# A change to a kernel

A Trainium2 kernel in raw Bass. Each change is traced through the code before it is run; then its result is given, and at the end why.

## The inputs

From the reference program:

~~~python
kernel_name = 'mk_xattn_ffn_d2_seqx_r8_9e25c6'
~~~

The reference program's inputs, by name, type and shape:

~~~text
x: float32 [4, 256, 128]
ctx_768: float32 [4, 256, 96]
L0_xattn_Wq: float32 [128, 128]
L0_xattn_bq: float32 [128]
L0_xattn_Wk: float32 [96, 128]
L0_xattn_bk: float32 [128]
L0_xattn_Wv: float32 [96, 128]
L0_xattn_bv: float32 [128]
L0_ffn_gate_w: float32 [64, 128]
L0_ffn_gate_b: float32 [64]
L0_ffn_w1: float32 [64, 88, 128]
L0_ffn_w2: float32 [64, 128, 88]
L0_ffn_w3: float32 [64, 88, 128]
L0_ffn_ws1: float32 [176, 128]
L0_ffn_ws2: float32 [128, 176]
L0_ffn_ws3: float32 [176, 128]
L1_xattn_Wq: float32 [128, 128]
L1_xattn_bq: float32 [128]
L1_xattn_Wk: float32 [128, 96]
L1_xattn_bk: float32 [128]
L1_xattn_Wv: float32 [128, 96]
L1_xattn_bv: float32 [128]
L1_xattn_Wo: float32 [128, 128]
L1_xattn_bo: float32 [128]
L1_ffn_Wr: float32 [128, 8]
L1_ffn_W1: float32 [8, 128, 512]
L1_ffn_b1: float32 [8, 512]
L1_ffn_W2: float32 [8, 512, 128]
L1_ffn_b2: float32 [8, 128]
~~~

## The kernel

This version passes the check below. Parts that the changes do not touch are left out, as marked.

~~~python
from contextlib import ExitStack
import concourse.bass as bass
from concourse import mybir
F32 = mybir.dt.float32
F32R = mybir.dt.float32r
BF16 = mybir.dt.bfloat16
F16 = mybir.dt.float16
I32 = mybir.dt.int32
U32 = mybir.dt.uint32
ALU = mybir.AluOpType
ACT = mybir.ActivationFunctionType
X = mybir.AxisListType.X
P = 128
T = 1024
NC = T // P
NB = 4
TB = T // NB
KV = 256
CD = 96
EPS = 1e-5
E0, K0, CAP0, I0 = 64, 6, 64, 88
SI = 2 * I0
GE = 8
NG = E0 // GE
GS = GE * CAP0
NPAIR = GS // P
NH, HD = 16, 8
PARTS_Q = (0, 1, 2, 0, 1, 2, 0, 1)
PARTS_K = (0, 0, 0, 1, 1, 1, 2, 2)
NCOMB = len(PARTS_Q)
KROWS = NCOMB * HD
VW = HD + 1
RING0 = 3
WCOLS = GE * (SI + P)
NPROB = 8
LAG = 17
TAIL_AT = {"transposes": 22, "division": 22, "normed transposes": 24, "normed copy": 24,
           "output": 26, "residual": 26}
TAIL_STEP = 6
TAIL_LAST = {6: dict(zip(TAIL_AT, (65, 65, 66, 66, 67, 67))),
             7: dict(zip(TAIL_AT, (66, 66, 67, 67, 68, 68)))}
NORMED_BANK = [7] * 7 + [4]
STATISTICS, NORMALISE, NORM_T, NORMED, OPERANDS = (48, 68), (49, 70), (54, 70), (54, 70), (54, 71)
ROUTER_LOGITS, ROUTER_SUB, ROUTER_EXP, ROUTER_CHOICES = (56, 72), (56, 72), (57, 73), (58, 73)
ROUTER_RANKS, ROUTER_WEIGHTS, ROUTER_T, ROUTER_WT = (60, 74), (60, 75), (63, 76), (63, 76)
ROUTER_BANK, ROUTER_BANK_T, SUM_BANK = (1, 7), (0, 7), (7, 1, 2)
LAST_CHUNKS = ((0, 4), (4, 2), (6, 2))
TILE0 = NB * NH
QS = [(0, 0), (1, 0), (0, 1), (1, 1)] + [(e, h2) for e in range(2, 8) for h2 in range(2)]
def rows_at(q):
    return min(4 * q + 5, 62)
SCALE1 = 1.0 / float(HD) ** 0.5
SLOTS = LAG + 64 + 64 + 2
E1, F1 = 8, 512
RING1 = 3
CAP1 = int(T * 1.25 / E1)
NF = F1 // P
A_WQ0, A_WQ1, A_WO1, A_GATE, A_WS1, A_WS3, A_WR, A_END = 0, 128, 256, 384, 448, 624, 800, 808
B_BQ0, B_BQ1, B_B1, B_B2, B_END = 0, 1, 2, 34, 42
def view(ap, *dims):
    return bass.AP(ap.tensor, ap.offset, [list(ap.ap[0])] + [list(d) for d in dims])
def build(nc, x_in, ctx_in, packa_in, packc_in, bias_in, gateb_in, bo_in, ws2_in, w13_in, w2_in,
          ew1_in, ew2_in, out):
    with ExitStack() as ctx:
        def sb(name, shape, dt=F32):
            return ctx.enter_context(nc.sbuf_tensor(name, shape, dt))
        def sem(name):
            return ctx.enter_context(nc.semaphore(name))
        def sems(name, n):
            return [sem(f"{name}{i}") for i in range(n)]
        bank = [ctx.enter_context(nc.psum_tensor(f"bank{i}", [P, 512], F32)) for i in range(8)]
        ident = sb("ident", [P, P])
        identb = sb("identb", [P, P], BF16)
        tri = sb("tri", [P, P], BF16)
        ones = sb("ones", [P, P], BF16)
        iota_i = sb("iota_i", [P, E0], I32)
        iota_e = sb("iota_e", [P, E0])
        iota_s = sb("iota_s", [P, CAP0], BF16)
# ... lines 79 to 95 left out
        xnT = sb("xnT", [P, T])
        big = sb("big", [P, NH * T // 2])
        pbuf = sb("pbuf", [P, 2, NC * GS], BF16)
        work = pbuf[:, :, :].rearrange("p a n -> p (a n)").bitcast(F32)
# ... lines 100 to 117 left out
        NW = 5
# ... lines 119 to 121 left out
        SH_BANKS = [(6, 5), (0, 1), (6, 5), (0, 1)]
        GATE_BANK = [4, 7]
        def w13(e):
            at = (e // GE) % RING0 * WCOLS + (e % GE) * SI
            return big[:, at:at + SI]
        def w2(e):
            at = (e // GE) % RING0 * WCOLS + GE * SI + (e % GE) * P
            return big[0:I0, at:at + P]
        xb = ctxT[:, :].rearrange("p (a s) -> p a s", a=2)
        PTs = [splits[:, :, :], frbuf[:, 1024:1024 + NPAIR * T].rearrange("p (j t) -> p j t", j=NPAIR)]
        NS = 4
        wslot = sb("wslot", [P, NS, NPAIR])
        slot_token = sb("slot_token", [P, NS, NPAIR], U32)
        token_f = sb("token_f", [P, NS, NPAIR])
        token_i = sb("token_i", [P, NC, 2], I32)
        xg = sb("xg", [P, 2, NPAIR, P])
        sil, gv = sb("sil", [P, NPAIR, I0]), sb("gv", [P, NPAIR, I0])
        gT = sb("gT", [I0, NPAIR, P])
        yh = frbuf[:, 0:512].rearrange("p (j d) -> p j d", j=NPAIR)
        yl = frbuf[:, 512:1024].rearrange("p (j d) -> p j d", j=NPAIR)
        ks = sb("ks", [P, NH, T], BF16)
        qs = big[:, :].bitcast(BF16).rearrange("p (b h t) -> p b h t", b=NB, h=NH)
        parts = sb("parts", [P, 3, T], BF16)
        vaug = sb("vaug", [P, NC, NH, VW])
        nm1, nmr, rden = (score[:, :, :].rearrange("p c e -> p (c e)")[:, i * P:(i + 1) * P]
                          .rearrange("p (c h) -> p c h", c=NC) for i in range(3))
        nmp = sb("nmp", [P, NC, 2, 3, NH // 2], BF16)
        nmT = [xg[0:24, i, :, :].rearrange("p j d -> p (j d)").bitcast(BF16) for i in range(2)]
        prob1 = work.rearrange("p (r n) -> p r n", r=NPROB)
# ... lines 151 to 155 left out
        NA = 3
        acth = frbuf[:, 2 * T:2 * T + NA * 512].rearrange("p (r n) -> p r n", r=NA)
        actl = frbuf[:, 2 * T + NA * 512:2 * T + 2 * NA * 512].rearrange("p (r n) -> p r n", r=NA)
        accT = qbuf
        wbc = vbuf[:, :, :].rearrange("p c d -> p (c d)").rearrange("p (a t) -> p a t", a=2)
        ywt = kbuf[:, :].rearrange("p (a t) -> p a t", a=2)
        rp, rtop, ridxf, wtok, wres = (
            sres[:, :, :].rearrange("p c e -> p (c e)")[:, i * NC * E1:(i + 1) * NC * E1]
            .rearrange("p (c e) -> p c e", c=NC) for i in range(5))
        ridx = sb("ridx", [P, NC, 8], U32)
        roh = sb("roh", [P, NC, 2, E1], BF16)
        rkeep = sres[:, :, :].rearrange("p c e -> p (c e)")[:, 5 * NC * E1:7 * NC * E1].rearrange(
            "p (c k e) -> p c k e", c=NC, k=2)
        rtv, rsum = sb("rtv", [P, NC, 2]), sb("rsum", [P, NC])
        wparts = sb("wparts", [P, NC, 3, E1], BF16)
        wT = biased[0:3 * E1, :, :].rearrange("p c e -> p (c e)")[:, 0:512].bitcast(BF16)
        xn_dram = nc.dram_tensor("normalised", [T, P], F32, kind="Internal").ap()
        kscratch = nc.dram_tensor("k_parts", [3, P, T], BF16, kind="Internal").ap()
        qscratch = nc.dram_tensor("q_parts", [NB, 3, P, TB], BF16, kind="Internal").ap()
        ld_x, ld_ctx, ld_packa, ld_packc, ld_small = (
            sems("ld_x", 2), sem("ld_ctx"), sem("ld_packa"), sem("ld_packc"), sem("ld_small"))
        ld_w0, ld_w1 = sems("ld_w0_", NG), sems("ld_w1_", E1)
        c_row, c_all, c_iota = sem("c_row"), sem("c_all"), sem("c_iota")
        dve_step, pool_step = sem("dve_step"), sem("pool_step")
        ln_var, ln_rstd, ln_out, ln_tps, ln_tsb = (
            sem("ln_var"), sem("ln_rstd"), sem("ln_out"), sem("ln_tps"), sem("ln_tsb"))
        k0_ps, k0_sb, v0_ps, v0_sb = sem("k0_ps"), sem("k0_sb"), sem("v0_ps"), sem("v0_sb")
        k1_ps, k1_hi, k1_res, k1_mid, k1_lo = (
            sem("k1_ps"), sem("k1_hi"), sem("k1_res"), sem("k1_mid"), sem("k1_lo"))
        v1_ps, v1_sb, kd_out, ks_in = sem("v1_ps"), sem("v1_sb"), sem("kd_out"), sem("ks_in")
        q0_ps, q0_sb, s0_ps, m0_sb, p0_sb = (
            sem("q0_ps"), sem("q0_sb"), sem("s0_ps"), sem("m0_sb"), sem("p0_sb"))
        t0_ps, t0_sb, o0_ps, x1_sb = sem("t0_ps"), sem("t0_sb"), sem("o0_ps"), sem("x1_sb")
# ... lines 189 to 195 left out
        a_step = sem("a_step")
        xn_out, e_xg = sem("xn_out"), sems("e_xg", NG)
        e_H, e_sil, e_gv, e_gTp, e_gT = (
            sem("e_H"), sem("e_sil"), sem("e_gv"), sem("e_gTp"), sem("e_gT"))
        e_Y, e_yh, e_yl, e_comb = sem("e_Y"), sem("e_yh"), sem("e_yl"), sem("e_comb")
        z_sb, z_T, x2_sb = sem("z_sb"), sem("z_T"), sem("x2_sb")
        q1_ps, q1_f, q1_hi, q1_res, q1_mid, q1_lo = (
            sem("q1_ps"), sem("q1_f"), sem("q1_hi"), sem("q1_res"), sem("q1_mid"), sem("q1_lo"))
        qd_out, qs_in, nm_in = sems("qd_out", NB), sems("qs_in", NB), sems("nm_in", 2 * NB)
        a_zero, a_S, a_max, a_nmp, a_nmTp, a_nmT, a_ST, a_exp = (
            sem("a_zero"), sem("a_S"), sem("a_max"), sem("a_nmp"), sem("a_nmTp"), sem("a_nmT"),
# ... lines 207 to 217 left out
        def half(h2):
            return slice(h2 * 512, h2 * 512 + 512)
        def chunk(c):
            return slice(c * P, (c + 1) * P)
        def batch(b):
            return slice(b * TB, (b + 1) * TB)
        LN_CHUNKS = ([range(0, 4), range(4, 8)] * 2 + [range(2 * b, 2 * b + 2) for b in range(NB)]
                     + [range(0, 4), range(4, 8)])
        LN_BANK = [0, 1, 2, 3, 4, 5, 4, 5, 0, 7]
        Z_BANK = [2, 3, 0, 1]
        def ln_before(step):
            return max([s + 1 for s in range(step) if set(LN_CHUNKS[s]) & set(LN_CHUNKS[step])],
                       default=0)
        NT = 2 * E1 * NF
        def query_rest(b):
            return (ra, rb)[b // 2][:, b % 2 * TB:(b % 2 + 1) * TB]
        def shared_silu(i):
            return silu_sh[:, i // 2, i % 2, :]
        def tail_chunk(step, e):
            for c in range(NC):
                if TAIL_LAST[c][step] == e if c in TAIL_LAST else (
                        NH * (c // 2) + TAIL_AT[step] + TAIL_STEP * (c % 2) == e):
                    return c
            return None
# ... lines 242 to 244 left out
        def _(sp):
            def group_weights(g):
                at = g % RING0 * WCOLS
                es = slice(g * GE, (g + 1) * GE)
                sp.dma_start(big[:, at:at + GE * SI].rearrange("p (e i) -> p e i", e=GE),
                             w13_in[:, es, :]).then_inc(ld_w0[g], 16)
                sp.dma_start(big[0:I0, at + GE * SI:at + WCOLS].rearrange("p (e d) -> p e d", e=GE),
                             w2_in[:, es, :]).then_inc(ld_w0[g], 16)
            def expert_weights(e):
                sp.dma_start(ew[:, e % RING1, 0, :], ew1_in[:, e, :]).then_inc(ld_w1[e], 16)
                sp.dma_start(ew[:, e % RING1, 1, :].rearrange("p (f d) -> p f d", f=NF),
                             ew2_in[:, e, :, :]).then_inc(ld_w1[e], 16)
            for h2 in range(2):
                sp.dma_start(x[:, 4 * h2:4 * h2 + 4, :],
                             x_in.rearrange("(c p) d -> p c d", p=P)[:, 4 * h2:4 * h2 + 4, :]
                             ).then_inc(ld_x[h2], 16)
            sp.dma_start(packa[:, :], packa_in).then_inc(ld_packa, 16)
            sp.dma_start(biases[:, :], bias_in).then_inc(ld_small, 16)
            sp.dma_start(gateb[:, :], gateb_in.to_broadcast([P, E0])).then_inc(ld_small, 16)
            sp.dma_start(bo[:, :], bo_in.to_broadcast([P, P])).then_inc(ld_small, 16)
            sp.dma_start(ws2[:, :, :], ws2_in).then_inc(ld_small, 16)
            for g in range(RING0):
                group_weights(g)
            sp.wait_ge(k1_hi, 2)
            sp.wait_ge(k1_mid, 2)
            sp.wait_ge(k1_lo, 2)
            sp.dma_start(kscratch.rearrange("j p t -> p j t"), parts[:, :, :]).then_inc(kd_out, 16)
            sp.wait_ge(kd_out, 16)
            def keys_stacked(i):
                sp.dma_start(ks[i * HD:(i + 1) * HD, :, :],
                             kscratch[PARTS_K[i]].rearrange("(d h) t -> d h t", d=HD)
                             ).then_inc(ks_in, 16)
            sp.wait_ge(xn_out, 32)
            for i in range(NCOMB):
                keys_stacked(i)
            for g in range(RING0, NG):
                sp.wait_ge(e_Y, g - RING0 + 1)
                group_weights(g)
            sp.wait_ge(sh_sb, 4)
            for e in range(2):
                expert_weights(e)
            sp.wait_ge(e_PTv, NG)
            sp.wait_ge(e_PTa, NG)
            expert_weights(2)
            def queries_stacked(b):
                sp.wait_ge(q1_hi, b + 1)
                sp.wait_ge(q1_mid, b + 1)
                sp.dma_start(qscratch[b, 0:2].rearrange("j p t -> p j t"),
                             parts[:, 0:2, batch(b)]).then_inc(qd_out[b], 16)
                sp.wait_ge(q1_lo, b + 1)
                sp.dma_start(qscratch[b, 2], parts[:, 2, batch(b)]).then_inc(qd_out[b], 16)
                sp.wait_ge(qd_out[b], 32)
                rows = qscratch[b].rearrange("j (d h) t -> (j d) h t", d=HD)
                for i in range(0, NCOMB, 3):
                    n = min(3, NCOMB - i)
                    sp.dma_start(qs[i * HD:(i + n) * HD, b, :, :], rows[0:n * HD]
                                 ).then_inc(qs_in[b], 16)
            def maxima_stacked(k):
                b, hs8 = k // 2, slice(k % 2 * 8, k % 2 * 8 + 8)
                sp.wait_ge(a_nmT, k + 1)
                for part in range(3):
                    sp.dma_start(qs[KROWS + part:KROWS + part + 1, b, hs8, :],
                                 nmT[k % 2][part * 8:(part + 1) * 8, batch(b)]
                                 ).then_inc(nm_in[k], 16)
            queries_stacked(0)
            queries_stacked(1)
            sp.wait_ge(c_all, 1 + NB)
            for k in range(2 * NB):
                maxima_stacked(k)
                if k < 2:
                    queries_stacked(2 + k)
            for e in range(RING1, E1):
                sp.wait_ge(f_w2, e - RING1 + 1)
                expert_weights(e)
            for i, (c, n) in enumerate(LAST_CHUNKS):
                sp.wait_ge(x4_sb, i + 1)
                sp.dma_start(out.rearrange("(c p) d -> p c d", p=P)[:, c:c + n, :],
                             x[:, c:c + n, :]).then_inc(st_out, 16)
            sp.wait_ge(st_out, 16 * len(LAST_CHUNKS))
        @block.gpsimd
        def _(pool):
            steps = [0]
            def chained(ins):
                steps[0] += 1
                ins.then_inc(pool_step, 1)
                pool.wait_ge(pool_step, steps[0])
# ... lines 331 to 335 left out
            pool.memset(identb[:, :], 0.0)
            chained(pool.memset(ones[:, :], 1.0))
            chained(pool.memset(selw[:, :, :], 0.0))
            pool.affine_select(out=ident[:, :], in_=ident[:, :], compare_op=ALU.not_equal, fill=1.0,
                               base=0, pattern=[[-1, P]], channel_multiplier=1)
            pool.affine_select(out=identb[:, :], in_=identb[:, :], compare_op=ALU.not_equal,
                               fill=1.0, base=0, pattern=[[-1, P]], channel_multiplier=1)
            pool.affine_select(out=tri[:, :], in_=ones[:, :], compare_op=ALU.is_ge, fill=0.0,
                               base=0, pattern=[[1, P]], channel_multiplier=-1)
            chained(pool.iota(iota_i[:, :], pattern=[[1, E0]], base=0, channel_multiplier=0))
            chained(pool.tensor_copy(iota_e[:, :], iota_i[:, :]))
            pool.tensor_scalar(iota_s[:, :], iota_e[:, :], 1.0, None, ALU.add).then_inc(c_all, 1)
            def power(step):
                n = len(LN_CHUNKS[step])
                cs = slice(LN_CHUNKS[step][0], LN_CHUNKS[step][0] + n)
                pool.wait_ge(ln_var, step + 1)
                if ln_before(step):
                    pool.wait_ge(ln_out, ln_before(step))
                pool.tensor_tensor(out=rstd[:, cs], in0=veps[:, cs], in1=mhalf[:, 0:n],
                                   op=ALU.pow).then_inc(ln_rstd, 1)
# ... lines 356 to 359 left out
            chained(pool.iota(token_i[:, :, 1], pattern=[[0, NC]], base=0, channel_multiplier=1))
            row_i = xg[:, :, :, :].rearrange("p a j d -> p (a j d)").bitcast(I32)
            chained(pool.iota(row_i, pattern=[[1, T]], base=0, channel_multiplier=0))
            pool.tensor_copy(iota_t, row_i).then_inc(c_iota, 1)
            pool.wait_ge(c_iota, 1)
            chained(pool.tensor_copy(sparts[:, :, :, 3:5],
                                     view(token_i[:, 0, 0:1], (2, NC), (0, E0), (1, 2))))
            for part in range(3):
                chained(pool.affine_select(
                    out=selw[:, :, :], in_=selw[:, :, :], compare_op=ALU.not_equal, fill=1.0,
                    base=-E1 * part, pattern=[[-1, E1], [0, P]], channel_multiplier=1))
            for h2 in range(2):
                pool.wait_ge(k1_res, h2 + 1)
                pool.tensor_copy(parts[:, 1, half(h2)], (ra, rb)[h2][:, :]).then_inc(k1_mid, 1)
            pool.wait_ge(k1_mid, 2)
            chained(pool.memset(ks[KROWS:P, :, :].bitcast(F32), 0.0))
            power(2)
            power(3)
            pool.wait_ge(ln_rstd, 4)
            for h2 in range(2):
                cs = slice(4 * h2, 4 * h2 + 4)
                pool.wait_ge(g_score, h2 + 1)
                chained(pool.tensor_copy(sparts[:, cs, :, 0], score[:, cs, :]))
                chained(pool.tensor_tensor(out=sres[:, cs, :], in0=score[:, cs, :],
                                           in1=sparts[:, cs, :, 0], op=ALU.subtract))
                chained(pool.tensor_copy(sparts[:, cs, :, 1], sres[:, cs, :]))
                pool.tensor_tensor(out=sparts[:, cs, :, 2], in0=sres[:, cs, :],
                                   in1=sparts[:, cs, :, 1], op=ALU.subtract).then_inc(g_parts, 1)
            pool.wait_ge(g_parts, 2)
            pool.wait_ge(xn_out, 32)
            for g in range(NG):
                pool.wait_ge(e_id, g + 1)
                if g >= 2:
                    pool.wait_ge(e_xgT, g - 1)
                for j in range(NPAIR):
                    pool.indirect_dma_start(
                        out=xg[:, g % 2, j, :], out_offset=None, in_=xn_dram,
                        in_offset=bass.IndirectOffsetOnAxis(
                            ap=slot_token[:, g % NS, j:j + 1], axis=0)).then_inc(e_xg[g], 16)
            ones_pair = 0x3F803F80
            chained(pool.memset(ks[KROWS:KROWS + 3, :, :].bitcast(I32), ones_pair))
            def query_zeros(b):
                n = NH * TB // 2
                pool.memset(big[KROWS:P, b * n:(b + 1) * n], 0.0).then_inc(c_all, 1)
            pool.wait_ge(e_Y, NG - 2)
            query_zeros(3)
            pool.wait_ge(e_Y, NG)
            for b in range(3):
                query_zeros(b)
            pool.wait_ge(c_all, 1 + NB)
            for step in range(4, 8):
                power(step)
            pool.wait_ge(ln_out, 8)
            pool.wait_ge(ld_small, 64)
            pool.tensor_tensor(out=x[:, :, :], in0=x[:, :, :], in1=view(bo[:, :], (0, NC), (1, P)),
                               op=ALU.add).then_inc(x2_sb, 1)
            def maxima_parts(k):
                cs, h8 = slice(2 * (k // 2), 2 * (k // 2) + 2), slice(k % 2 * 8, k % 2 * 8 + 8)
                pool.wait_ge(a_max, 8 * (k + 1))
                chained(pool.tensor_copy(nmp[:, cs, k % 2, 0, :], nm1[:, cs, h8]))
                chained(pool.tensor_tensor(out=nmr[:, cs, h8], in0=nm1[:, cs, h8],
                                           in1=nmp[:, cs, k % 2, 0, :], op=ALU.subtract))
                chained(pool.tensor_copy(nmp[:, cs, k % 2, 1, :], nmr[:, cs, h8]))
                pool.tensor_tensor(out=nmp[:, cs, k % 2, 2, :], in0=nmr[:, cs, h8],
                                   in1=nmp[:, cs, k % 2, 1, :],
                                   op=ALU.subtract).then_inc(a_nmp, 1)
            def split_weights(e, i):
                high, low, done, split = ((w1h, w1l, f_H, f_w1), (w2h, w2l, f_Y, f_w2))[i]
                pool.wait_ge(ld_w1[e], 32)
                if e >= 2:
                    pool.wait_ge(done, NF * (1 + max(QS.index((e - 2, h2)) for h2 in range(2))))
                chained(pool.tensor_copy(high[:, e % 2, :], ew[:, e % RING1, i, :]))
                pool.tensor_tensor(out=low[:, e % 2, :], in0=ew[:, e % RING1, i, :],
                                   in1=high[:, e % 2, :].bitcast(F32),
                                   op=ALU.subtract).then_inc(split, 1)
            pool.wait_ge(e_comb, NG - 1 + NB)
            for k in range(2 * NB):
                maxima_parts(k)
# ... lines 438 to 445 left out
        def _(a):
# ... lines 447 to 449 left out
            def normalised_rows(h2):
                a.wait_ge(ln_out, 3 + h2)
                a.dma_start(xn_dram.rearrange("(c p) d -> p c d", p=P)[:, 4 * h2:4 * h2 + 4, :],
                            xn[:, 4 * h2:4 * h2 + 4, :]).then_inc(xn_out, 16)
# ... lines 454 to 460 left out
            def first_keys1(h2):
                a.wait_ge(k1_ps, h2 + 1)
                a.copy(parts[:, 0, half(h2)], bank[h2][:, :]).then_inc(k1_hi, 1)
            def values1(h2):
                a.wait_ge(v1_ps, h2 + 1)
                for c in range(4):
                    ins = a.copy(vaug[:, 4 * h2 + c, :, 0:HD],
                                 bank[2 + h2][:, chunk(c)].rearrange("p (h d) -> p h d", h=NH))
                ins.then_inc(v1_sb, 1)
            def norm_transposed(step):
                a.wait_ge(ln_tps, step + 1)
                at, n = LN_CHUNKS[step][0] * P, len(LN_CHUNKS[step]) * P
                a.copy(xnT[:, at:at + n], bank[LN_BANK[step]][:, 0:n]).then_inc(ln_tsb, 1)
            norm_transposed(0)
            norm_transposed(1)
            def exp0(c):
                a.wait_ge(m0_sb, c + 1)
                a.activation(prob0[:, c, :], bank[4 + c % 2][:, 0:KV], ACT.Exp,
                             bias=nm0[:, c:c + 1], accum_out=sum0[:, c:c + 1]).then_inc(p0_sb, 1)
# ... lines 480 to 492 left out
            def shared_activation(i):
                a.wait_ge(sh_ps, i + 1)
                a.activation(shared_silu(i), bank[SH_BANKS[i][0]][0:I0, :], ACT.Silu
                             ).then_inc(sh_sil, 1)
            a.wait_ge(c_all, 1)
            a.copy(vaug[:, :, :, HD:HD + 1],
                   ones[:, :].rearrange("p (c h o) -> p c h o", c=NC, h=NH)).then_inc(v1_sb, 1)
            for h2 in range(2):
                if h2 == 1:
# ... lines 502 to 509 left out
            def gathered(g):
                a.wait_ge(e_xgT, g + 1)
                if g >= 2:
                    a.wait_ge(e_H, 2 * (g - 1))
                a.copy(xb[:, g % 2, :], bank[3][:, :]).then_inc(e_xb, 1)
            def last_onehot(g):
                a.wait_ge(e_id, g + 1)
                if g >= 2:
                    a.wait_ge(e_comb, g - 1)
                a.activation(xnT[:, :], iota_t, ACT.Abs, bias=token_f[:, g % NS, 3:4], scale=-1.0
                             ).then_inc(a_step, 1)
                a.wait_ge(a_step, g + 1)
                a.activation(PTs[g % 2][:, 3, :], xnT[:, :], ACT.Relu, bias=1.0, scale=-1.0
                             ).then_inc(e_PTa, 1)
# ... lines 524 to 526 left out
            for g in range(NG):
# ... lines 528 to 538 left out
                if g + 1 < NG:
                    gathered(g + 1)
                    last_onehot(g + 1)
                a.wait_ge(e_Y, g + 1)
                a.copy(yh, bank[7][:, :].rearrange("p (j d) -> p j d", j=NPAIR)).then_inc(e_yh, 1)
            for b in range(NB):
                a.wait_ge(e_comb, NG + b)
                a.copy(xnT[:, batch(b)], bank[b % 2][:, b // 2 * TB:(b // 2 + 1) * TB]
                       ).then_inc(z_sb, 1)
            def query_parts(b):
                a.wait_ge(q1_f, b + 1)
                a.copy(parts[:, 0, batch(b)], qf[:, batch(b)]).then_inc(q1_hi, 1)
                a.wait_ge(q1_res, b + 1)
                a.copy(parts[:, 1, batch(b)], query_rest(b)).then_inc(q1_mid, 1)
            a.wait_ge(kd_out, 16)
            a.wait_ge(z_T, 1)
            norm_transposed(4)
# ... lines 556 to 621 left out
        def _(pe):
            def mm(out_, lhsT, rhs, start=True, stop=True):
                return pe.matmul(out_, lhsT, rhs, start=start, stop=stop, skip_group_check=True)
# ... lines 625 to 627 left out
            ctxr = ctxT[0:CD + 1, :]
            def context_keys(first, w, done):
                for h2 in range(2):
                    mm(bank[first + h2][:, :], packc[:, w, :], ctxr[:, half(h2)]).then_inc(done, 1)
            def context_values(first, w, done, chunks=range(NC)):
                for c in chunks:
                    ins = mm(bank[first + c // 4][:, chunk(c % 4)], ctxr[:, chunk(c)],
                             packc[:, w, :])
                    if c % 4 == 3:
                        ins.then_inc(done, 1)
            context_keys(0, 0, k0_ps)
            context_values(2, 1, v0_ps)
            def norm_transposes(step):
                pe.wait_ge(ln_out, step + 1)
                if step in (2, 3):
                    pe.wait_ge(v1_sb, step - 1)
                if step == 8:
                    pe.wait_ge(a_max, NB * NH)
                for i, c in enumerate(LN_CHUNKS[step]):
                    ins = pe.transpose(bank[LN_BANK[step]][:, chunk(i)], xn[:, c, :], ident[:, :])
                ins.then_inc(ln_tps, 1)
            pe.wait_ge(c_all, 1)
            pe.wait_ge(k0_sb, 2)
            norm_transposes(0)
# ... lines 652 to 658 left out
            def scores0(c):
                if c % 4 == 0:
                    pe.wait_ge(q0_sb, c // 4 + 1)
                if c >= 2:
                    pe.wait_ge(p0_sb, c - 1)
                mm(bank[4 + c % 2][:, 0:KV], q0T[:, chunk(c)], k0T[:, batch(c // 2)]
                   ).then_inc(s0_ps, 1)
            def values0(c):
                pe.wait_ge(t0_sb, c + 1)
                if c >= 2:
                    pe.wait_ge(x1_sb, c - 1)
                else:
                    pe.wait_ge(k1_res, c + 1)
                b = c // 2
                mm(bank[c % 2][:, 0:P], probT0[:, c, 0:P], v0[:, 2 * b, :], stop=False)
                mm(bank[c % 2][:, 0:P], probT0[:, c, P:KV], v0[:, 2 * b + 1, :],
                   start=False).then_inc(o0_ps, 1)
# ... lines 676 to 694 left out
            def gate_logits(h2):
                pe.wait_ge(ln_tsb, 2 + h2 + 1)
                for c in range(4 * h2, 4 * h2 + 4):
                    ins = mm(bank[GATE_BANK[h2]][:, c * E0:(c + 1) * E0], xnT[:, chunk(c)],
                             packa[:, A_GATE:A_GATE + E0])
                ins.then_inc(g_ps, 1)
            def gate_ranks(h2):
                pe.wait_ge(g_sel, h2 + 1)
                for c in range(4 * h2, 4 * h2 + 4):
                    o = bank[GATE_BANK[h2]][:, c * E0:(c + 1) * E0]
                    for cc in range(c):
                        mm(o, ones[:, :], selb[:, cc, :], start=(cc == 0), stop=False)
                    ins = mm(o, tri[:, :], selb[:, c, :], start=(c == 0))
                ins.then_inc(g_rank, 1)
            def shared_hidden(i):
                ih, h2 = i // 2, i % 2
                b1, b3 = SH_BANKS[i]
                if i == 0:
                    pe.wait_ge(p0_sb, NC)
                    pe.wait_ge(t0_sb, NC)
                mm(bank[b1][0:I0, :], packa[:, A_WS1 + ih * I0:A_WS1 + (ih + 1) * I0],
                   xnT[:, half(h2)])
                mm(bank[b3][0:I0, :], packa[:, A_WS3 + ih * I0:A_WS3 + (ih + 1) * I0],
                   xnT[:, half(h2)]).then_inc(sh_ps, 1)
            def two_batches(tokens, i):
                return view(tokens[:, batch(i)], (2 * TB, 2), (1, TB))
            def shared_outputs(i):
                for ih in range(2):
                    mm(bank[i][:, :], ws2[:, ih, :], two_batches(hs[ih], i),
                       start=(ih == 0), stop=False)
# ... lines 725 to 732 left out
            def onehot(g, c, j):
                return onehots[g % 2][:, c * GS + j * P:c * GS + (j + 1) * P]
            def gathered_transposes(g):
                pe.wait_ge(e_xg[g], 16 * NPAIR)
                if g >= 1:
                    pe.wait_ge(e_xb, g)
                for j in range(NPAIR):
                    ins = pe.transpose(bank[3][:, chunk(j)], xg[:, g % 2, j, :], ident[:, :])
                ins.then_inc(e_xgT, 1)
# ... lines 742 to 756 left out
            def slot_numbers(g):
                pe.wait_ge(e_P, NC * (g + 1))
                if g >= 1:
                    pe.wait_ge(e_id, g)
                for j in range(NPAIR):
                    for c in range(NC):
                        ins = mm(bank[2][:, 2 * NW * j:2 * NW * (j + 1)], onehot(g, c, j),
                                 sparts[:, c, g * GE + 2 * j:g * GE + 2 * j + 2, :].rearrange(
                                     "p e k -> p (e k)"), start=(c == 0), stop=(c == NC - 1))
                ins.then_inc(e_W, 1)
            def hidden(g):
                pe.wait_ge(e_xb, g + 1)
                pe.wait_ge(ld_w0[g], 32)
                if g >= 1:
                    pe.wait_ge(e_gv, g)
                for j in range(NPAIR):
                    for s in range(2):
                        ins = mm(bank[5 + j // 2][64 * s:64 * s + 64, (j % 2) * SI:(j % 2 + 1) * SI],
                                 xb[:, g % 2, j * P + 64 * s:j * P + 64 * s + 64],
                                 w13(g * GE + 2 * j + s))
                    if j % 2:
                        ins.then_inc(e_H, 1)
            def hidden_transposes(g):
                pe.wait_ge(e_gv, g + 1)
                for j in range(NPAIR):
                    ins = pe.transpose(bank[4][0:I0, chunk(j)], gv[:, j, :], ident[:, :])
                ins.then_inc(e_gTp, 1)
            def outputs(g):
                pe.wait_ge(e_gT, g + 1)
                if g >= 1:
                    pe.wait_ge(e_yl, g)
                for j in range(NPAIR):
                    for s in range(2):
                        ins = mm(bank[7][64 * s:64 * s + 64, chunk(j)],
                                 gT[:, j, 64 * s:64 * s + 64], w2(g * GE + 2 * j + s))
                ins.then_inc(e_Y, 1)
            pe.wait_ge(g_parts, 2)
            slot_numbers(0)
# ... lines 795 to 801 left out
            for g in range(NG):
# ... lines 803 to 811 left out
                hidden_transposes(g)
                if g + 1 < NG:
                    gathered_transposes(g + 1)
                outputs(g)
            def sum_transposes0(b):
                pe.wait_ge(z_sb, b + 1)
                for i in range(2):
                    ins = pe.transpose(bank[Z_BANK[b]][:, chunk(i)], xnT[:, chunk(2 * b + i)],
                                       ident[:, :])
                ins.then_inc(z_T, 1)
            for b in range(NB):
                if b >= 2:
                    pe.wait_ge(z_sb, b - 1)
                combine(NG - 1, b)
                if b >= 1:
                    sum_transposes0(b - 1)
            sum_transposes0(NB - 1)
            def queries1(b):
                pe.wait_ge(ln_tsb, 4 + b + 1)
                if b >= 2:
                    pe.wait_ge(q1_f, b - 1)
                mm(bank[6 + b % 2][:, 0:TB], packa[:, A_WQ1:A_WQ1 + P], xnT[:, batch(b)]
                   ).then_inc(q1_ps, 1)
            norm_transposes(4)
            norm_transposes(5)
            queries1(0)
            queries1(1)
            for b in (2, 3):
                norm_transposes(4 + b)
                queries1(b)
            transposed = {"maxima": 0, "outputs": 0}
            def max_scores(m):
                b, hp, i = m // NH, m % NH // 2, m % 2
                if m >= 2:
                    pe.wait_ge(a_max, m - 1)
                if m % NH == 0:
                    pe.wait_ge(qs_in[b], 48)
                for j in range(2):
                    h = 2 * hp + j
                    ins = mm(bank[m % 2][:, j * KV:(j + 1) * KV], qs[:, b, h, chunk(i)],
                             ks[:, h, batch(b)])
                ins.then_inc(a_S, 1)
            def maxima_transposes(k):
                pe.wait_ge(a_nmp, k + 1)
                if transposed["outputs"]:
                    pe.wait_ge(a_on, transposed["outputs"])
                transposed["maxima"] += 1
                for i in range(2):
                    ins = pe.transpose(bank[4][0:24, :].bitcast(BF16)[:, chunk(i)],
                                       nmp[:, 2 * (k // 2) + i, k % 2, :, :].rearrange(
                                           "p j h -> p (j h)"),
                                       identb[:, :])
                ins.then_inc(a_nmTp, 1)
            def exp_scores(e):
                b, h = e // NH, e % NH
                if h % 8 == 0:
                    pe.wait_ge(nm_in[e // 8], 48)
                if e >= 2:
                    pe.wait_ge(a_exp, e - 1)
                for kc in range(2):
                    ins = mm(bank[2 + e % 2][:, kc * TB:(kc + 1) * TB],
                             ks[:, h, chunk(2 * b + kc)], qs[:, b, h, :])
                ins.then_inc(a_ST, 1)
            def head_values(hg, kc):
# ... lines 876 to 881 left out
                for i in range(4):
                    h = 4 * g4 + i
                    ins = mm(bank[5 + g4 // 2][32 * i:32 * i + VW,
                                               (g4 % 2) * TB:(g4 % 2 + 1) * TB],
                             vaug[:, 2 * b + kc, h, :],
                             prob1[:, (4 * hg + i) % NPROB, kc * TB:(kc + 1) * TB],
                             start=(kc == 0), stop=(kc == 1))
                if kc == 1:
                    ins.then_inc(a_O, 1)
            def output_transposes(c):
                b, i = c // 2, c % 2
                pe.wait_ge(a_oun, 2 * b + 2)
                pe.wait_ge(a_nmT, transposed["maxima"])
                if c >= 1:
                    pe.wait_ge(a_on, c)
                transposed["outputs"] += 1
                for g4 in range(4):
                    at = g4 * TB + i * P
                    ins = pe.transpose(bank[4][:, chunk(g4)], oun[:, at:at + P], ident[:, :])
                ins.then_inc(a_oT, 1)
            def normed_transposes(c):
                pe.wait_ge(a_on, c + 1)
                if 1 <= c < NC - 1:
                    pe.wait_ge(x3_sb, c)
                pe.transpose(bank[NORMED_BANK[c]][:, 0:P], onrm[:, c, :], ident[:, :]).then_inc(a_onTp, 1)
            def attention_out(c):
                pe.wait_ge(a_onT, c + 1)
                mm(bank[NORMED_BANK[c]][:, 0:P], onT[:, chunk(c)], packa[:, A_WO1:A_WO1 + P]).then_inc(a_out, 1)
            pe.wait_ge(c_all, 1 + NB)
            pe.wait_ge(v1_sb, 3)
            pe.wait_ge(ks_in, 16 * NCOMB)
            def router_logits(h2):
                pe.wait_ge(ln_tsb, 8 + h2 + 1)
                if h2 == 0:
                    pe.wait_ge(a_max, NB * NH)
                for c in range(4 * h2, 4 * h2 + 4):
                    ins = mm(bank[ROUTER_BANK[h2]][:, c * E1:(c + 1) * E1], xnT[:, chunk(c)],
                             packa[:, A_WR:A_WR + E1])
                ins.then_inc(r_ps, 1)
            def router_ranks(h2):
                pe.wait_ge(r_oh, h2 + 1)
                for c in range(4 * h2, 4 * h2 + 4):
                    o = bank[ROUTER_BANK[h2]][:, c * 2 * E1:(c + 1) * 2 * E1]
                    for cc in range(c):
                        mm(o, ones[:, :], roh[:, cc, :, :].rearrange("p k e -> p (k e)"),
                           start=(cc == 0), stop=False)
                    ins = mm(o, tri[:, :], roh[:, c, :, :].rearrange("p k e -> p (k e)"),
                             start=(c == 0))
                ins.then_inc(r_rank, 1)
            def router_transposes(h2):
                pe.wait_ge(r_wp, h2 + 1)
                for c in range(4 * h2, 4 * h2 + 4):
                    ins = pe.transpose(
                        bank[ROUTER_BANK_T[h2]][0:3 * E1, :].bitcast(BF16)[:, chunk(c)],
                        wparts[:, c, :, :].rearrange("p k e -> p (k e)"), identb[:, :])
                ins.then_inc(r_wTp, 1)
            def ffn_hidden(n):
# ... lines 939 to 945 left out
                if n == 2:
                    pe.wait_ge(a_exp, NB * NH - 1)
                if n >= 3:
                    pe.wait_ge(f_act, n - 2)
# ... lines 950 to 954 left out
            def ffn_out(n):
                q, f = n // NF, n % NF
                e = QS[q][0]
                if n == 0:
                    pe.wait_ge(a_exp, NB * NH)
                if n == NF:
                    pe.wait_ge(x3_sb, NC)
# ... lines 962 to 972 left out
            def weight_rows(q):
                e, h2 = QS[q]
                pe.wait_ge(r_wT, h2 + 1)
                if q < 2:
                    pe.wait_ge(a_oun, 2 * NB)
                else:
                    pe.wait_ge(f_wbc, q - 1)
                mm(bank[5 + q % 2][:, :], selw[:, e, :], wT[:, half(h2)]).then_inc(f_bc, 1)
            def sum_transposes(i):
                first, n = LAST_CHUNKS[i]
                pe.wait_ge(f_acc, 2 * (E1 - 1) - 1 + i)
                if i == 0:
                    pe.wait_ge(r_wT, 2)
                for c in range(n):
                    ins = pe.transpose(bank[SUM_BANK[i]][:, chunk(c)],
                                       accT[:, chunk(first + c)], ident[:, :])
                ins.then_inc(f_oT, 1)
# ... lines 990 to 1024 left out
        def _(v):
            steps = [0]
            def chained(ins):
                steps[0] += 1
                ins.then_inc(dve_step, 1)
                v.wait_ge(dve_step, steps[0])
            def statistics(step):
                cs = LN_CHUNKS[step]
                for c in cs:
                    ins = v.bn_stats(st[:, c, :], x[:, c, :])
                chained(ins)
                for c in cs:
                    ins = v.bn_aggr(mv[:, c, :], st[:, c, :])
                chained(ins)
                v.tensor_scalar(veps[:, cs[0]:cs[-1] + 1], mv[:, cs[0]:cs[-1] + 1, 1], EPS, None,
                                ALU.add).then_inc(ln_var, 1)
            def normalise(step):
                v.wait_ge(ln_rstd, step + 1)
                if ln_before(step):
                    v.wait_ge(ln_tps, ln_before(step))
                for c in LN_CHUNKS[step]:
                    ins = v.tensor_scalar(xn[:, c, :], x[:, c, :], mv[:, c, 0:1], rstd[:, c:c + 1],
                                          ALU.subtract, ALU.mult)
                ins.then_inc(ln_out, 1)
# ... lines 1049 to 1055 left out
            def keys1_residual(h2):
                v.wait_ge(k1_hi, h2 + 1)
                v.tensor_tensor(out=(ra, rb)[h2][:, :], in0=bank[h2][:, :],
                                in1=parts[:, 0, half(h2)], op=ALU.subtract).then_inc(k1_res, 1)
            def keys1_last(h2):
                v.wait_ge(k1_mid, h2 + 1)
                v.tensor_tensor(out=parts[:, 2, half(h2)], in0=(ra, rb)[h2][:, :],
                                in1=parts[:, 1, half(h2)], op=ALU.subtract).then_inc(k1_lo, 1)
            v.wait_ge(ld_small, 64)
            for h2 in range(2):
# ... lines 1066 to 1068 left out
            def maximum0(c):
                v.wait_ge(s0_ps, c + 1)
                v.tensor_reduce(nm0[:, c:c + 1], bank[4 + c % 2][:, 0:KV], X, ALU.max,
                                negate=True).then_inc(m0_sb, 1)
            def residual1(c):
                v.wait_ge(p0_sb, c + 1)
                chained(v.reciprocal(rs0[:, c:c + 1], sum0[:, c:c + 1]))
                v.wait_ge(o0_ps, c + 1)
                v.scalar_tensor_tensor(out=x[:, c, :], in0=bank[c % 2][:, 0:P],
                                       scalar=rs0[:, c:c + 1], in1=x[:, c, :], op0=ALU.mult,
                                       op1=ALU.add).then_inc(x1_sb, 1)
# ... lines 1080 to 1096 left out
            def gate_less_maximum(h2):
                cs = slice(4 * h2, 4 * h2 + 4)
                logits = bank[GATE_BANK[h2]][:, h2 * 256:(h2 + 1) * 256].rearrange(
                    "p (c e) -> p c e", c=4)
                v.wait_ge(g_ps, h2 + 1)
                chained(v.tensor_reduce(nmg[:, cs], logits, X, ALU.max, negate=True))
                v.tensor_tensor(out=gate_tmp(ra, h2), in0=logits,
                                in1=view(nmg[:, cs], (1, 4), (0, E0)), op=ALU.add
                                ).then_inc(g_sub, 1)
            def gate_tmp(t, h2):
                return t[:, h2 * 256:(h2 + 1) * 256].rearrange("p (c e) -> p c e", c=4)
# ... lines 1108 to 1128 left out
            def gate_slots(h2):
                v.wait_ge(g_rank, h2 + 1)
                for c in range(4 * h2, 4 * h2 + 4):
                    ins = v.tensor_tensor(
                        out=view(rk[:, 0, c, 0, 0:1], (NC * GE * 2, NG), (2, GE), (1, 2)),
                        in0=view(bank[GATE_BANK[h2]][:, c * E0:c * E0 + 1],
                                 (GE, NG), (1, GE), (0, 2)),
                        in1=view(selb[:, c, 0:1], (GE, NG), (1, GE), (0, 2)), op=ALU.mult)
                chained(ins)
# ... lines 1138 to 1145 left out
            def dispatch(g, chunks=range(NC)):
                if g >= 2:
                    v.wait_ge(e_W, g - 1)
                n, c = len(chunks), chunks[0]
                v.tensor_tensor(out=view(onehots[g % 2][:, c * GS:c * GS + 1], (CAP0, n * GE),
                                         (2, CAP0 // 2), (1, 2)),
                                in0=view(rk[:, g, c, 0, 0:1], (2, n * GE), (0, CAP0 // 2), (1, 2)),
                                in1=view(iota_s[:, 0:1], (0, n * GE), (2, CAP0 // 2), (1, 2)),
                                op=ALU.is_equal).then_inc(e_P, n)
            dispatch(0, range(0, 4))
            gate_slots(1)
            def slot_values(g):
                v.wait_ge(e_W, g + 1)
                for s in range(2):
                    ps = slice(64 * s, 64 * s + 64)
                    v.reduce_sum(wslot[ps, g % NS, :],
                                 view(bank[2][ps, NW * s:NW * s + 1], (2 * NW, NPAIR), (1, 3)), X)
                    ins = v.reduce_sum(
                        token_f[ps, g % NS, :],
                        view(bank[2][ps, NW * s + 3:NW * s + 4], (2 * NW, NPAIR), (1, 2)), X)
                chained(ins)
                v.tensor_copy(slot_token[:, g % NS, :], token_f[:, g % NS, :]).then_inc(e_id, 1)
            def slot_onehots(g):
                v.wait_ge(e_id, g + 1)
                if g >= 2:
                    v.wait_ge(e_comb, g - 1)
                for j in range(NPAIR - 1):
                    ins = v.tensor_scalar(PTs[g % 2][:, j, :], iota_t, token_f[:, g % NS, j:j + 1],
                                          None, ALU.is_equal)
                ins.then_inc(e_PTv, 1)
            def shared_product(i):
                v.wait_ge(sh_sil, i + 1)
                v.tensor_tensor(out=hs[i // 2][:, half(i % 2)], in0=bank[SH_BANKS[i][1]][0:I0, :],
                                in1=shared_silu(i), op=ALU.mult).then_inc(sh_sb, 1)
# ... lines 1180 to 1211 left out
            def residual2(b):
                v.wait_ge(z_T, b + 1)
                xb2 = x[:, 2 * b:2 * b + 2, :]
                v.tensor_tensor(out=xb2, in0=xb2,
                                in1=bank[Z_BANK[b]][:, 0:TB].rearrange(
                                    "p (c d) -> p c d", c=2), op=ALU.add).then_inc(x2_sb, 1)
            def statistics2(b):
                v.wait_ge(x2_sb, b + 1)
                statistics(4 + b)
            def queries(b):
                v.wait_ge(q1_ps, b + 1)
                v.tensor_scalar(qf[:, batch(b)], bank[6 + b % 2][:, 0:TB],
                                biases[:, B_BQ1:B_BQ1 + 1], SCALE1, ALU.add,
                                ALU.mult).then_inc(q1_f, 1)
            def query_residual(b):
                v.wait_ge(q1_hi, b + 1)
                v.tensor_tensor(out=query_rest(b), in0=qf[:, batch(b)], in1=parts[:, 0, batch(b)],
                                op=ALU.subtract).then_inc(q1_res, 1)
            def query_last(b):
                v.wait_ge(q1_mid, b + 1)
                v.tensor_tensor(out=parts[:, 2, batch(b)], in0=query_rest(b),
                                in1=parts[:, 1, batch(b)], op=ALU.subtract).then_inc(q1_lo, 1)
            residual2(0)
            statistics2(0)
# ... lines 1236 to 1251 left out
            def operands(h2):
                v.wait_ge(ln_tsb, 8 + h2 + 1)
                chained(v.tensor_copy(xTh[:, half(h2)], xnT[:, half(h2)]))
                v.tensor_tensor(out=xTl[:, half(h2)], in0=xnT[:, half(h2)],
                                in1=xTh[:, half(h2)].bitcast(F32), op=ALU.subtract
                                ).then_inc(r_x, 1)
            def router_less_maximum(h2):
                cs = slice(4 * h2, 4 * h2 + 4)
                logits = bank[ROUTER_BANK[h2]][:, h2 * 4 * E1:(h2 + 1) * 4 * E1].rearrange(
                    "p (c e) -> p c e", c=4)
                v.wait_ge(r_ps, h2 + 1)
                chained(v.tensor_reduce(rsum[:, cs], logits, X, ALU.max, negate=True))
                v.tensor_tensor(out=rp[:, cs, :], in0=logits, in1=view(rsum[:, cs], (1, 4), (0, E1)),
                                op=ALU.add).then_inc(r_sub, 1)
# ... lines 1266 to 1306 left out
            def weighted(q, at=0, n=512):
                e, h2 = QS[q]
                acc = accT[:, h2 * 512 + at:h2 * 512 + at + n]
                v.wait_ge(f_Y, NF * (q + 1))
                v.wait_ge(f_wbc, q + 1)
                v.scalar_tensor_tensor(out=acc if e == 0 else ywt[:, h2, at:at + n],
                                       in0=bank[3 + q % 2][:, at:at + n],
                                       scalar=biases[:, B_B2 + e:B_B2 + e + 1],
                                       in1=wbc[:, q % 2, at:at + n], op0=ALU.add,
                                       op1=ALU.mult).then_inc(f_yw, 1)
            def summed(q, at=0, n=512):
                e, h2 = QS[q]
                acc = accT[:, h2 * 512 + at:h2 * 512 + at + n]
                if e >= 1:
                    v.wait_ge(f_yw, q + 1 + at // n)
                    if sums[0]:
                        v.wait_ge(f_acc, sums[0])
                    sums[0] += 1
                    v.tensor_tensor(out=acc, in0=acc, in1=ywt[:, h2, at:at + n],
                                    op=ALU.add).then_inc(f_acc, 1)
# ... lines 1327 to 1386 left out
            def layer_sum(i):
                c, n = LAST_CHUNKS[i]
                v.wait_ge(f_oT, i + 1)
                v.tensor_tensor(out=x[:, c:c + n, :], in0=x[:, c:c + n, :],
                                in1=bank[SUM_BANK[i]][:, 0:n * P].rearrange(
                                    "p (c d) -> p c d", c=n), op=ALU.add).then_inc(x4_sb, 1)
# ... lines 1393 to 1399 left out
def kernel(**inputs):
# ... lines 1401 to 1405 left out
    def by_feature(w):
        return w.reshape(-1, NH, HD).transpose(0, 2, 1).reshape(-1, P)
# ... lines 1408 to 1430 left out
    args = [nc.dram_tensor(k, v.shape, mybir.dt.from_np(v.dtype), kind="ExternalInput").ap()
            for k, v in arrays.items()]
    args.append(nc.dram_tensor("out_x", (T, P), F32, kind="ExternalOutput").ap())
# ... lines 1434 to 1437 left out
~~~

## The check

Each version is built for the chip and then run in the instruction-level simulator with its race detector on. The run must end, and the outputs must be finite and agree with the reference within bounds. A version can fail by a data race, a semaphore race, a deadlock, NaN or inf, wrong values, a read of memory that it has not written, or a refusal by the build. The simulator fills memory that was never written with NaN and refuses most reads of bytes that still belong to an earlier tile.

## Change 1, to the kernel above

~~~diff
--- before.py
+++ after.py
@@ -51,6 +51,7 @@
     return min(4 * q + 5, 62)
 SCALE1 = 1.0 / float(HD) ** 0.5
 SLOTS = LAG + 64 + 64 + 2
+KPAD = 32
 E1, F1 = 8, 512
 RING1 = 3
 CAP1 = int(T * 1.25 / E1)
@@ -170,7 +171,7 @@
         wparts = sb("wparts", [P, NC, 3, E1], BF16)
         wT = biased[0:3 * E1, :, :].rearrange("p c e -> p (c e)")[:, 0:512].bitcast(BF16)
         xn_dram = nc.dram_tensor("normalised", [T, P], F32, kind="Internal").ap()
-        kscratch = nc.dram_tensor("k_parts", [3, P, T], BF16, kind="Internal").ap()
+        kscratch = nc.dram_tensor("k_parts", [3, P, T + KPAD], BF16, kind="Internal").ap()
         qscratch = nc.dram_tensor("q_parts", [NB, 3, P, TB], BF16, kind="Internal").ap()
         ld_x, ld_ctx, ld_packa, ld_packc, ld_small = (
             sems("ld_x", 2), sem("ld_ctx"), sem("ld_packa"), sem("ld_packc"), sem("ld_small"))
@@ -268,21 +269,35 @@
             sp.wait_ge(k1_hi, 2)
             sp.wait_ge(k1_mid, 2)
             sp.wait_ge(k1_lo, 2)
-            sp.dma_start(kscratch.rearrange("j p t -> p j t"), parts[:, :, :]).then_inc(kd_out, 16)
+            sp.dma_start(kscratch.rearrange("j p t -> p j t")[:, :, 0:T], parts[:, :, :]
+                         ).then_inc(kd_out, 16)
             sp.wait_ge(kd_out, 16)
             def keys_stacked(i):
                 sp.dma_start(ks[i * HD:(i + 1) * HD, :, :],
-                             kscratch[PARTS_K[i]].rearrange("(d h) t -> d h t", d=HD)
+                             kscratch[PARTS_K[i]].rearrange("(d h) t -> d h t", d=HD)[:, :, 0:T]
                              ).then_inc(ks_in, 16)
             sp.wait_ge(xn_out, 32)
             for i in range(NCOMB):
                 keys_stacked(i)
+            sp.wait_ge(c_all, 2)
+            for i in range(3):
+                sp.dma_start(ks[KROWS + i:KROWS + i + 1, :, :].rearrange("p h t -> p (h t)"),
+                             ones[:, :]).then_inc(ks_in, 16)
             for g in range(RING0, NG):
                 sp.wait_ge(e_Y, g - RING0 + 1)
                 group_weights(g)
             sp.wait_ge(sh_sb, 4)
             for e in range(2):
                 expert_weights(e)
+            def query_zeros(b):
+                n = NH * TB // 2
+                for i in range(2):
+                    sp.dma_start(big[KROWS + 32 * i:KROWS + 32 * (i + 1), b * n:(b + 1) * n],
+                                 ks[P - 32:P, :, :].rearrange("p h t -> p (h t)").bitcast(F32)[:, 0:n]
+                                 ).then_inc(qs_in[b], 16)
+            for done, b in ((NG - 2, 3), (NG - 1, 0), (NG, 1), (NG, 2)):
+                sp.wait_ge(e_Y, done)
+                query_zeros(b)
             sp.wait_ge(e_PTv, NG)
             sp.wait_ge(e_PTa, NG)
             expert_weights(2)
@@ -308,7 +323,6 @@
                                  ).then_inc(nm_in[k], 16)
             queries_stacked(0)
             queries_stacked(1)
-            sp.wait_ge(c_all, 1 + NB)
             for k in range(2 * NB):
                 maxima_stacked(k)
                 if k < 2:
@@ -372,7 +386,7 @@
                 pool.wait_ge(k1_res, h2 + 1)
                 pool.tensor_copy(parts[:, 1, half(h2)], (ra, rb)[h2][:, :]).then_inc(k1_mid, 1)
             pool.wait_ge(k1_mid, 2)
-            chained(pool.memset(ks[KROWS:P, :, :].bitcast(F32), 0.0))
+            pool.memset(ks[KROWS:P, :, :].bitcast(F32), 0.0).then_inc(c_all, 1)
             power(2)
             power(3)
             pool.wait_ge(ln_rstd, 4)
@@ -396,17 +410,6 @@
                         out=xg[:, g % 2, j, :], out_offset=None, in_=xn_dram,
                         in_offset=bass.IndirectOffsetOnAxis(
                             ap=slot_token[:, g % NS, j:j + 1], axis=0)).then_inc(e_xg[g], 16)
-            ones_pair = 0x3F803F80
-            chained(pool.memset(ks[KROWS:KROWS + 3, :, :].bitcast(I32), ones_pair))
-            def query_zeros(b):
-                n = NH * TB // 2
-                pool.memset(big[KROWS:P, b * n:(b + 1) * n], 0.0).then_inc(c_all, 1)
-            pool.wait_ge(e_Y, NG - 2)
-            query_zeros(3)
-            pool.wait_ge(e_Y, NG)
-            for b in range(3):
-                query_zeros(b)
-            pool.wait_ge(c_all, 1 + NB)
             for step in range(4, 8):
                 power(step)
             pool.wait_ge(ln_out, 8)
@@ -845,7 +848,7 @@
                 if m >= 2:
                     pe.wait_ge(a_max, m - 1)
                 if m % NH == 0:
-                    pe.wait_ge(qs_in[b], 48)
+                    pe.wait_ge(qs_in[b], 32 + 48)
                 for j in range(2):
                     h = 2 * hp + j
                     ins = mm(bank[m % 2][:, j * KV:(j + 1) * KV], qs[:, b, h, chunk(i)],
@@ -907,9 +910,8 @@
             def attention_out(c):
                 pe.wait_ge(a_onT, c + 1)
                 mm(bank[NORMED_BANK[c]][:, 0:P], onT[:, chunk(c)], packa[:, A_WO1:A_WO1 + P]).then_inc(a_out, 1)
-            pe.wait_ge(c_all, 1 + NB)
             pe.wait_ge(v1_sb, 3)
-            pe.wait_ge(ks_in, 16 * NCOMB)
+            pe.wait_ge(ks_in, 16 * (NCOMB + 3))
             def router_logits(h2):
                 pe.wait_ge(ln_tsb, 8 + h2 + 1)
                 if h2 == 0:
~~~

### Trace

1. Hunks in order.
- `KPAD = 32`: new constant.
- `kscratch` becomes `[3, P, 1056]` bf16.
- SP: the store to and the loads from `kscratch` are sliced `0:T`.
- SP: `wait_ge(c_all, 2)`, then three DMAs `ones` → `ks` rows 64, 65, 66, each +16 on `ks_in`.
- SP: `query_zeros(b)` as two DMAs from `ks[96:128]` into `big[64:96]` and `big[96:128]`, each +16 on `qs_in[b]`, behind `e_Y` ≥ 6, 7, 8, 8 for b = 3, 0, 1, 2.
- SP: `wait_ge(c_all, 1 + NB)` before `maxima_stacked` removed.
- Pool: the zero memset of `ks[64:128]` increments `c_all` instead of being chained.
- Pool: ones memset, zero memsets of `big`, the waits `e_Y` ≥ 6, `e_Y` ≥ 8 and `c_all` ≥ 5 removed.
- PE: `qs_in[b]` threshold 48 → 80; `c_all` wait removed; `ks_in` threshold 128 → 176.

2. Padding. Are the pad columns read? The store writes `[:, :, 0:T]` and every load reads `[:, :, 0:T]`, so columns 1024..1055 are never touched. The split `(d h)` of 128 rows into 8 × 16 still works with a pitch of 1056. `sp.wait_ge(kd_out, 16)` orders the loads after the store.

3. `c_all`. Increments: the `iota_s` tensor_scalar (value 1), then the `ks` memset (value 2). Many chained waits on `pool_step` lie between them, so the order is fixed. The waiters for 1 (ACT, PE) are met by the first; SP's wait for 2 only by the memset. Pool itself no longer waits for the memset; its next instructions, `power(2)` and `power(3)`, touch `rstd`, `veps`, `mhalf`, not `ks`. No deadlock: the memset needs only `k1_mid` ≥ 2, already required by SP earlier.

4. Ones DMAs. Destination `ks[64+i:65+i]` flattened: `[1, 16*1024]` = 16384 bf16. Source `ones[:, :]`: `[128, 128]` = 16384 bf16. Counts and dtypes agree, so no cast is needed on the SP queue. The shapes differ; whether the builder accepts that, the Trainium skill does not say, though the unchanged `maxima_stacked` also pairs `[1, 8, 256]` with `[8, 256]`. This stays an open risk. Write after write against the zero memset is closed by `sp.wait_ge(c_all, 2)`; `ones` was written before `c_all` reached 1. `ks_in` totals 8×16 + 3×16 = 176 = 16×11, the full count, matching PE's wait.

5. Zero source. `ks[96:128]` as fp32 has 8192 columns; `n = 16*256/2 = 2048` fits. Rows 96..127 are zeroed by the memset and not touched by the ones DMAs (64..66) or the key loads (0..63). SP passed `c_all` ≥ 2 before.

6. Zeros against the weight ring in `big`. `WCOLS = 8*(176+128) = 2432`. Slots: 0 = columns 0..2431, 1 = 2432..4863, 2 = 4864..7295; `big` has 8192 columns. Within a slot w13 takes the first 1408 columns (all partitions), w2 the last 1024 (partitions 0..87). Last tenants: group 6 in slot 0, group 7 in slot 1, group 5 in slot 2. `e_Y` counts `outputs(g)`, value g+1, on the last matmul; the Trainium skill (TensorE: Matmul & The Clock Gate) states matmuls complete in program order, so it covers `hidden(g)` as well.
- b = 3: columns 6144..8191, slot 2, group 5, `e_Y` ≥ 6. Closed.
- b = 0: columns 0..2047, slot 0 only, group 6, `e_Y` ≥ 7. Closed by exactly `NG - 1`.
- b = 1: 2048..4095, slots 0 and 1, `e_Y` ≥ 8.
- b = 2: 4096..6143, slots 1 and 2, `e_Y` ≥ 8.
The weight loads themselves completed before `hidden(g)` through `ld_w0[g]` ≥ 32. Group 7's load (slot 1), possibly in flight at b = 3 or b = 0, shares no column with them.

7. SP queue position. The `e_Y` waits come after `sh_sb` ≥ 4 and before `e_PTv`/`e_PTa` ≥ 8. `outputs(7)` needs group 7's weights, issued earlier, and nothing later on SP. No cycle in the printed lines.

8. `qs_in[b]`. Two zero DMAs (32) plus three query DMAs for i = 0, 3, 6 (48) = 80, the full total; PE's wait cannot be met early. Query DMAs write rows 0..63, zeros rows 64..127: disjoint.

9. Removed `sp.wait_ge(c_all, 1 + NB)`: are the maxima rows ordered after the zero DMAs? `maxima_stacked(k)` writes `qs[64..66, b]`, which the zeros also write. The Trainium skill (DMA: Bandwidth & Descriptors) warns that the same queue does not order two DMAs, so a chain is needed. SP waits `a_nmT` ≥ k+1, which follows `a_nmTp`, `a_nmp`, and `a_max` ≥ 8(k+1). The `a_max` increments are left out; by the waits in `max_scores` they count maxima of scores m, each following `a_S`. For k = 0: m = 0..7, and m = 0 waited `qs_in[0]` ≥ 80. For k = 2: `a_max` ≥ 24 covers m = 16, which waited `qs_in[1]`. For k = 6: 56 covers m = 48, `qs_in[3]`. The zeros have landed each time.

10. Removed Pool waits. The old `e_Y` ≥ 8 and `c_all` ≥ 5 stood before `power(4)`. `power(4)` keeps `ln_var` ≥ 5, which follows `statistics2(0)`, `residual2(0)`, `z_T` ≥ 1, and on PE that comes after `outputs(7)`. So Pool still stands behind all groups; `ln_out` ≥ `ln_before(4)` = 3 guards `rstd`. The neighbours before are the indirect gathers, which touch `xg` and `slot_token`, not `rstd`. The old `chained` on the zero memset also ordered the ones memset after it; step 4 replaces this.

11. Removed `pe.wait_ge(c_all, 1 + NB)`. It gave PE three things. Zeros of `big`: now per batch through `qs_in[b]` ≥ 80, in `max_scores`; `exp_scores` comes behind `nm_in`, later still by step 9. Ones in `ks`: through `ks_in` ≥ 176. Zero memset of `ks` rows 67..127: PE waits `ks_in` 176, which includes the ones DMAs, issued after SP saw `c_all` ≥ 2. The order holds transitively.

12. Later writers of the zero source. `ks` has no later writer in the printed lines, and `big` holds `qs` to the end. A leftover wait on `c_all` ≥ 5 in omitted lines would hang; the diff removes the three printed ones, and the omitted schedules (such as PE 990–1024, DVE 1327–1386, `combine`) are left out and not guessed at.

13. Values. In `max_scores` ks rows 64..66 are one and qs rows 64..66 zero, as before. For odd k the maxima of the first head half are written to heads 0..7 while later scores read heads 8..15; unchanged. The same bytes result.

14. Weighing. No unordered access, short count or cycle appears in the printed lines. The riskiest new access is the zero DMA for b = 0 into columns 0..2047 of `big` one group earlier than before, closed by `sp.wait_ge(e_Y, done)` with done = 7; next is maxima over zeros, closed through `pe.wait_ge(qs_in[b], 32 + 48)`. Remaining risks are a builder refusal of the shape-mismatched ones DMA and a detector complaint on a transitive order. The forecast is a pass.

Verdict before the run: it passes the check (chance of passing: 77 in 100).

### Result

The version failed with a data race.

~~~text
RaceCondition: Serialization hazard (Pool instruction with Q7 core 0 writing SBUF partitions 64-79 then Pool instruction with Q7 core 4 writing SBUF partitions 64-79): the earlier instruction is Pool instruction #31 and engine Pool is only synchronized with Pool instructions through #30 when the current instruction issues; two Q7 cores both reading, or both writing, the same 16 SBUF partitions at the same time can corrupt data and hang the Pool engine (seen on trn2 hardware). Make the Pool engine wait for the earlier instruction's completion before it issues the current one.
Earlier instruction:
I-264 :  PL Memset wait:S[k1_mid]>=2 out=[dt.float32@ks_set+524288:[[8192, 64], [1, 8192]]] mode=Const constant=0  update:S[c_all]++1
Current instruction:
I-267 :  PL TensorTensor wait:S[ln_out]>=1 out=[dt.float32@rstd_set:[[8, 128], [1, 4]]] in=[dt.float32@veps_set:[[8, 128], [1, 4]], dt.float32@mhalf_set:[[4, 128], [1, 4]]] op=AluOpType.pow  update:S[ln_rstd]++1
~~~

## Trying a fix

The message names the zero memset of `ks[KROWS:P, :, :]` (I-264, Pool instruction #31) and a `pow` of `power` on `rstd[:, 0:4]` (I-267). Pool is synchronized only through #30 when the `pow` issues. Q7 cores are counted from the operand's start partition: the memset starts at 64, so core 0 writes 64-79; the `pow` starts at 0, so core 4 writes 64-79. Two cores may thus write the same 16 partitions at once, though step 3 rightly finds the tensors disjoint. The change replaced `chained(...)` with `.then_inc(c_all, 1)`, dropping Pool's completion wait. A repair can supply that wait, or an explicit drain, before `power(2)`. Waiting on `c_all` at 2 keeps SP's signal. The deleted memsets of `ks` and `big` leave no second printed case.

~~~diff
--- before.py
+++ after.py
@@ -388,4 +388,5 @@
             pool.wait_ge(k1_mid, 2)
             pool.memset(ks[KROWS:P, :, :].bitcast(F32), 0.0).then_inc(c_all, 1)
+            pool.wait_ge(c_all, 2)
             power(2)
             power(3)
~~~

`c_all` reaches 2 only when the memset completes, after the increment from `iota_s`, so `power(2)` can no longer overlap it. The memset needs only `k1_mid` at 2, already met, so the wait adds no cycle. No increment changes, and SP's wait for 2 stands. What the first fault may have hidden is the later part: the ones DMAs, the zeros in `big`, or a `c_all` wait in left-out lines. The printed counts close, so a pass is likely. Chance of passing: 85 in 100.

The patched version passed the check.

The run confirms that Pool's wait on `c_all` removes the reported hazard, and the check found no second fault behind it; it was not run on a chip. The patch cures the fault: Pool again waits for the memset before `power(2)`, as the passing kernel did through `chained`. It gives up only the overlap of the memset with the Pool instructions after it. The ones and zero DMAs and SP's wait for 2 stay.

## Why change 1 failed

The deciding rule comes from the message: two Q7 cores must not both write, or both read, the same 16 partitions at once, even where the tensors share no bytes. The Trainium skill (GPSIMD Engine Reference) agrees that consecutive Pool instructions are no barrier between cores. Before the change, `chained` protected these lines through Pool's own wait on `pool_step`. The message reports the hazard as seen on trn2; no run on a chip is shown.

The trace in hindsight. Step 3 saw the removal and closed it wrongly: "Pool itself no longer waits for the memset; its next instructions, `power(2)` and `power(3)`, touch `rstd`, `veps`, `mhalf`, not `ks`." It took disjoint bytes as enough and never compared the partition ranges, 64..127 against 0..127.

The printed code pointed the other way. In the kernel before the change, the Pool memsets starting at `KROWS` were followed by a Pool-side wait before the next full-width Pool compute instruction: `chained` after the two `ks` memsets, and `pool.wait_ge(c_all, 1 + NB)` before `power(4)`. Step 10 listed that last wait and tested only data order; dropping it left no such hazard at `power(4)`, because the change deletes those memsets of `big` too. Step 14 then repeated the error with "No unordered access, short count or cycle appears in the printed lines".

Step 13 has the parity reversed: even k writes heads 0..7, odd k writes heads 8..15. Step 12's "`big` holds `qs` to the end" was not shown. The counts in steps 4, 6, 8 and 9 hold on recount. The ones DMA of mismatched shape, left open in step 4, stands in the patched version and builds.

To carry over. When a change leaves two Pool compute instructions without Pool's own completion wait between them, compare the start partitions and ranges of their operands, not only the tensors they touch. If two operands that are both written, or both read, overlap in partitions but start at different ones (here 64 and 0), check that Pool itself waits for the earlier instruction to complete before it issues the later one.
